# A change to a kernel

A Trainium2 kernel in raw Bass. Each change is traced through the code before it is run; then its result is given, and at the end why.

## The inputs

From the reference program:

~~~python
kernel_name = 'mk_flamingo_gated_d2_seqx_r8_72f58e'
~~~

The reference program's inputs, by name, type and shape:

~~~text
x: float32 [8, 128, 512]
ctx_4096: float32 [8, 128, 512]
mask_SxS2_bk0: bool [128, 128]
g_xattn: float32 [2]
g_ffn: float32 [2]
L0_ffn_lora_A: float32 [8, 16, 512]
L0_ffn_lora_B: float32 [8, 512, 16]
L0_ffn_W: float32 [512, 512]
L0_ffn_bias: float32 [512]
L0_ffn_lora_weights: float32 [8]
L1_xattn_w_q: float32 [512, 512]
L1_xattn_w_k: float32 [128, 512]
L1_xattn_w_v: float32 [128, 512]
L1_xattn_w_out: float32 [512, 512]
L1_ffn_A: float32 [64, 16, 512]
L1_ffn_B: float32 [64, 512, 16]
L1_ffn_Wr: float32 [64, 512]
~~~

## The kernel

This version passes the check below. Parts that the changes do not touch are left out, as marked.

~~~python
from contextlib import ExitStack
import numpy as np
import concourse.bass as bass
from concourse import mybir
F32 = mybir.dt.float32
BF16 = mybir.dt.bfloat16
F32R = mybir.dt.float32r
ALU = mybir.AluOpType
ACT = mybir.ActivationFunctionType
AX = mybir.AxisListType.X
B, S, D = 8, 128, 512
P = 128
C = D // P
PAIRS = B // 2
EPS = 1e-5
DELAYS = 9
TAKEN = -2.0 ** 127
HALF = S // 2
STAND_IN = -1.5 * 2.0 ** 127
FILL = 7
HEADS, GROUPS, DH = 32, 8, 16
HPG = HEADS // GROUPS
PAIRS_G = GROUPS // 2
VW = DH + 1
SLOTS = (0, 1, 0), (0, 0, 1)
TOP_ROW = 3 * 32
STACK = TOP_ROW + 4
EXPERTS, TOPK, RANK = 64, 16, 16
KR = EXPERTS * RANK
KC = KR // P
# ... lines 31 to 56 left out
MATS = list(transform_matrices())
def flamingo_kernel(nc, x, ctx_in, mask, mask_t, gates, w_base, lora_a, lora_b, lora_w, bias, wq, wk, wv, wo,
                    moe_a, moe_b, w_router, mats, parity, out):
    with ExitStack() as st:
        def sb(name, shape, dt=F32):
            return st.enter_context(nc.sbuf_tensor(name, shape, dt))
        def sem(name):
            return st.enter_context(nc.semaphore(name))
        def sems(name):
            return [sem(f"{name}{u}") for u in (0, 1)]
        X = sb("X", [P, B, D])
        stats = sb("stats", [P, B, 2])
        rstd = sb("rstd", [P, B])
        ident = sb("ident", [P, P])[:]
# ... lines 71 to 76 left out
        WQ = sb("WQ", [P, 2, C, D], F32R)
        WK = sb("WK", [P, 2, C, P], F32R)
        WV = sb("WV", [P, 2, C, P], F32R)
        WO = sb("WO", [P, 2, C, D], F32R)
# ... lines 81 to 90 left out
        def sb1(name, shape, dt=F32):
            return early.enter_context(nc.sbuf_tensor(name, shape, dt))
        M = sb1("M", [P, len(MATS), S])
# ... lines 94 to 97 left out
        LA = sb1("LA", [P, D])
        LB = sb1("LB", [P, D])
        lw = sb1("lw", [P, 2])
        BI = sb1("BI", [P, D])
# ... lines 102 to 118 left out
        MA = sb("MA", [P, 2, C, KR], F32R)
        MB = sb("MB", [P, 2, KC, D], F32R)
        WR = sb("WR", [P, 2, C, EXPERTS], F32R)
# ... lines 122 to 125 left out
        qst = sb("qst", [P, 2, PAIRS_G, D], F32R)
        kst = sb("kst", [P, 2, PAIRS_G, 2, S], F32R)
        vx = sb("vx", [P, 2, GROUPS, VW])
        xT3 = xT.rearrange("p u w c n -> p (u w c n)").rearrange("p (c w u n) -> p c w u n", c=C, w=2, u=2)
        att, aT = xn, xT
        ET = sb("ET", [P, 4, HPG, S])
        mx = sb("mx", [P, 2, 2, PAIRS_G, HPG])
        mT = sb("mT", [HEADS, 2, 2, S], F32R)
# ... lines 134 to 140 left out
        q_turn = nc.dram_tensor("q_turn", (P, 2, 2, HPG * S), F32, kind="Internal").ap()
        k_turn = nc.dram_tensor("k_turn", (P, 2, 2, 2 * S), F32, kind="Internal").ap()
        bank = st.enter_context(nc.psum_tensor("bank", [P, 8, D], F32))
# ... lines 144 to 166 left out
        xT_high = [sem(f"xT_high{p}") for p in range(4)]
        xT_low = [sem(f"xT_low{p}") for p in range(4)]
        y_mm = sem("y_mm")
        cT_high, cT_low, q_mm, q_high, q_low, k_mm, v_mm, k_set, k_high, k_low, v_set = (
            sem(n) for n in ("cT_high", "cT_low", "q_mm", "q_high", "q_low", "k_mm", "v_mm", "k_set", "k_high", "k_low", "v_set"))
        ones_set = sem("ones_set")
        stacked, maxima_in = sems("stacked"), sems("maxima_in")
        q_away, k_away = sem("q_away"), sem("k_away")
        score_mm, row_max, mT_mm, mT_high, mT_low = (sem(n) for n in ("score_mm", "row_max", "mT_mm", "mT_high", "mT_low"))
        less_mm, probs, av_mm = (sem(n) for n in ("less_mm", "probs", "av_mm"))
        inv_den, att_set, aT_mm, aT_high, aT_low, o_mm = (
            sem(n) for n in ("inv_den", "att_set", "aT_mm", "aT_high", "aT_low", "o_mm"))
        r_mm, h_mm, r_top, r_less, r_top2, r_less2, r_neg, r_exp, r_kept, r_sum, r_inv, gate_set = (
            sem(n) for n in ("r_mm", "h_mm", "r_top", "r_less", "r_top2", "r_less2", "r_neg", "r_exp",
                             "r_kept", "r_sum", "r_inv", "gate_set"))
        hg_set, hT_mm, hT_high, hT_low, e_mm, stored = (
            sem(n) for n in ("hg_set", "hT_mm", "hT_high", "hT_low", "e_mm", "stored"))
        staged = [(wq, WQ, None, 1.0), (wk, WK, None, 1.0), (wv, WV, None, 1.0), (wo, WO, 2, 1.0)]
        N_ATTN = len(staged)
        staged += [(w_router, WR, None, 1.0)]
        staged += [(moe_a[:, c:c + 2, :], MA[:, :, c:c + 2, :], None, 1.0) for c in range(0, C, 2)]
        staged += [(moe_b[:, c:c + 4, :], MB[:, :, c:c + 4, :], 3, 2.0) for c in range(0, KC, 4)]
        RING, LESS_RING, AV_BANK, SPARE = (0, 1, 2), (3, 4), (5, 6), 7
        STEPS = 2 * GROUPS
        AHEAD = {0: ("x", 0), 1: ("x", 1), 2: ("c", 0), 4: ("c", 1), 6: ("q", 0), 9: ("q", 1), 11: ("k", 0), 13: ("v", 1)}
        AHEAD_BANK = {("x", 0): 0, ("x", 1): 1, ("c", 0): 2, ("c", 1): 0, ("q", 0): 1, ("q", 1): 2, ("k", 0): 0, ("v", 1): 2}
        block = st.enter_context(nc.Block())
        @block.sync
        def _(sp):
            for u in (0, 1):
                for p in range(4):
                    sp.sem_inc(x_new[p][u], 1)
# ... lines 199 to 203 left out
            def both_halves(b, u):
                sp.wait_ge(cyc_out, 2 * b + 2)
                sp.dma_start(B1s[u][HALF + 1:S], B1s[u][1:HALF]).then_inc(cyc_twice[u], 16)
                sp.dma_start(B2s[u][1:HALF], B2s[u][HALF + 1:S]).then_inc(cyc_twice[u], 16)
                sp.dma_start(B2s[u][0:1], ctx_in[b, S - 1:S]).then_inc(cyc_twice[u], 16)
                sp.wait_ge(half_out, 2 * b + 2)
                sp.dma_start(C1s[u][HALF:S], C1s[u][0:HALF]).then_inc(half_twice[u], 16)
                sp.dma_start(C2s[u][0:HALF], C2s[u][HALF:S]).then_inc(half_twice[u], 16)
# ... lines 212 to 217 left out
            for u in (0, 1):
                sp.dma_start(ctx_s[:, u, :], ctx_in[u]).then_inc(ctx_ld[u], 16)
            def stack(pair, after_group):
                sp.wait_ge(q_low, 2 * pair + 2)
                sp.dma_start(q_turn, qp[:].rearrange("p w u j n -> p w u (j n)").bitcast(F32)).then_inc(q_away, 16)
                sp.wait_ge(k_low, pair + 1)
                sp.dma_start(k_turn, kp[:].rearrange("p w u e n -> p w u (e n)").bitcast(F32)).then_inc(k_away, 16)
                sp.wait_ge(q_away, 16 * pair + 16)
                for u in (0, 1):
                    if after_group:
                        after_group(u)
                    for slot, part in enumerate(SLOTS[0]):
                        sp.dma_start(qst[32 * slot:32 * slot + 32, u, :, :].bitcast(F32),
                                     q_turn.rearrange("(r p) w u n -> w u p r n", p=32)[part, u]).then_inc(stacked[u], 16)
                    if u == 0:
                        sp.wait_ge(k_away, 16 * pair + 16)
                    for slot, part in enumerate(SLOTS[1]):
                        sp.dma_start(kst[32 * slot:32 * slot + 32, u, :, :, :].rearrange("p r e n -> p r (e n)").bitcast(F32),
                                     k_turn.rearrange("(r p) w u n -> w u p r n", p=32)[part, u]).then_inc(stacked[u], 16)
            def maxima(i):
                for u in (0, 1):
                    sp.wait_ge(mT_low, 2 * i + u + 1)
                    for e in (0, 1):
                        for part in (0, 1):
                            row = TOP_ROW + 2 * e + part
                            sp.dma_start(qst[row:row + 1, u, :, :].rearrange("p r (j n) -> p (r j) n", j=HPG).bitcast(F32),
                                         mT[16 * e:16 * e + 16, u, part, :].bitcast(F32)).then_inc(maxima_in[u], 16)
            stack(0, None)
            with sp.Fori(0, PAIRS - 1) as i:
                for u in (0, 1):
                    sp.wait_ge(cT_mm[u], i + 1)
                    sp.dma_start(ctx_s[:, u, :], ctx_in[2 * i + u + 2]).then_inc(ctx_ld[u], 16)
                maxima(i)
                stack(i + 1, lambda u: sp.wait_ge(less_mm, STEPS * i + GROUPS * (u + 1)))
            maxima(PAIRS - 1)
            with sp.Fori(0, PAIRS) as i:
                for u in (0, 1):
                    sp.wait_ge(x_new[3][u], i + 2)
                    sp.dma_start(out[2 * i + u], X[:, 2 * i + u, :]).then_inc(stored, 16)
            sp.wait_ge(stored, 16 * B)
        @block.gpsimd
        def _(pool):
# ... lines 260 to 266 left out
            def inverse_std(p, b, u):
                pool.wait_ge(stats_done[p], b + 1)
                pool.wait_ge(consts_set, 5)
                g.tensor_tensor(rstd[:, bass.ds(b, 1)], stats[:, b, 1:2], neg_half[:], ALU.pow).then_inc(rstd_done[p], 1)
# ... lines 271 to 273 left out
            def split(n):
# ... lines 275 to 278 left out
                pool.dma_start(w, src).then_inc(raw_in, 16)
                scales = sum(x[2] is not None for x in staged[:n])
                pool.wait_ge(raw_in, 16 * (n + 1))
                if gate is not None:
# ... lines 283 to 320 left out
        def _(act):
            a = nc.scalar
            act.dma_start(g_in[:], gates).then_inc(gate_in, 16)
            act.dma_start(ident, mats[:, MATS.index("ID"), :]).then_inc(mats_in, 16)
            act.dma_start(mask_u8[:, 0, :], mask).then_inc(mask_in, 16)
            act.dma_start(mask_u8[:, 1, :], mask_t).then_inc(mask_in, 16)
# ... lines 327 to 334 left out
            def copy(dst, src):
                return a.activation(dst, src, ACT.Copy)
            def spectra_out(b, u, i):
                k = 4 * u
                act.wait_ge(cyc_mm, b + 1)
                copy(B1s[u][0:HALF + 1], bank[0:HALF + 1, k + 3, :]).then_inc(cyc_out, 1)
                copy(B2s[u][HALF:S], bank[HALF:S, k + 3, :]).then_inc(cyc_out, 1)
                act.wait_ge(half_mm[u], i + 1)
                copy(C1s[u][0:HALF], bank[0:HALF, k + 1, :]).then_inc(half_out, 1)
                copy(C2s[u][HALF:S], bank[HALF:S, k + 1, :]).then_inc(half_out, 1)
            def weights(b, u):
                k = 4 * u
                act.wait_ge(neg_top, b + 1)
                act.wait_ge(less8, C * b + C)
                for c in range(C):
                    a.activation(expc[:, u, c, :], bank[:, k + 0, c * S:(c + 1) * S], ACT.Exp,
                                 bias=ntop[:, u, c:c + 1]).then_inc(exp_c, 1)
                act.wait_ge(vals_sub, b + 1)
                a.activation(vals[:, u, :, :], vals[:, u, :, :], ACT.Exp).then_inc(vals_exp, 1)
            def weights_turned(b, u):
                act.wait_ge(wt_mm, b + 1)
                copy(wT[:, u, :], bank[:, 4 * u + 2, :]).then_inc(wt_out, 1)
# ... lines 357 to 371 left out
            with act.Fori(0, PAIRS) as i:
                for u in (0, 1):
                    act.wait_ge(xT_mm[1], 2 * i + u + 1)
                    copy(xT2[:, u, 0, :, :], bank[:, 4 + u, :]).then_inc(xT_high[1], 1)
            def ahead_high(pair, item, n):
                o = bank[:, AHEAD_BANK[item, n], :]
                if item == "x":
                    act.wait_ge(xT_mm[2], 2 * pair + n + 1)
                    copy(xT3[:, :, 0, n, :], o.rearrange("p (c n) -> p c n", c=C)).then_inc(xT_high[2], 1)
                elif item == "c":
                    act.wait_ge(cT_mm[n], pair + 1)
                    copy(cT[:, :, 0, n, :], o.rearrange("p (c n) -> p c n", c=C)).then_inc(cT_high, 1)
                elif item == "q":
                    act.wait_ge(q_mm, 2 * pair + n + 1)
                    for u in (0, 1):
                        copy(qp[:, 0, u, 2 * n:2 * n + 2, :],
                             o.rearrange("p (j u n) -> p j u n", j=2, u=2)[:, :, u, :]).then_inc(q_high, 1)
                elif item == "k":
                    act.wait_ge(k_set, 2 * pair + 2)
                    copy(kp[:, 0, :, :, :], kf[:]).then_inc(k_high, 1)
            def minus_maxima(i):
                for u in (0, 1):
                    act.wait_ge(mT_mm, 2 * i + u + 1)
                    a.activation(mT[:, u, 0, :], bank[0:HEADS, SPARE, 0:S], ACT.Copy, scale=-1.0).then_inc(mT_high, 1)
            def attention(i, ahead):
                minus_maxima(i)
                for s in range(STEPS):
                    if s >= 4:
                        act.wait_ge(av_mm, STEPS * i + s - 3)
                    act.wait_ge(less_mm, STEPS * i + s + 1)
                    a.activation(ET[:, s % 4, :, :], bank[:, LESS_RING[s % 2], :], ACT.Exp,
                                 scale=DH ** -0.5).then_inc(probs, 1)
                    if ahead and s in AHEAD:
                        ahead_high(i + 1, *AHEAD[s])
                    if s == 12:
                        act.wait_ge(aT_mm, 2 * i + 1)
                        copy(aT[:, 0, 0, :, :], bank[:, SPARE, :]).then_inc(aT_high, 1)
                act.wait_ge(aT_mm, 2 * i + 2)
                copy(aT[:, 1, 0, :, :], bank[:, SPARE, :]).then_inc(aT_high, 1)
            for item in AHEAD.values():
                ahead_high(0, *item)
            with act.Fori(0, PAIRS - 1) as i:
                attention(i, True)
            attention(PAIRS - 1, False)
            with act.Fori(0, PAIRS) as i:
                for u in (0, 1):
                    b = 2 * i + u
                    act.wait_ge(xT_mm[3], b + 1)
# ... lines 420 to 430 left out
        def _(dve):
            v = nc.vector
            def settle():
                v.memset(tick[:], 0.0)
            def token_stats(p, b, u):
                settle()
                v.bn_stats(bn[:, u, :], X[:, b, :]).then_inc(bn_done[p], 1)
                dve.wait_ge(bn_done[p], b + 1)
                settle()
                v.bn_aggr(mv[:, u, :], bn[:, u, :]).then_inc(mv_done[p], 1)
                dve.wait_ge(mv_done[p], b + 1)
                v.tensor_tensor(stats[:, b, :], mv[:, u, :], zero_eps[:], ALU.add).then_inc(stats_done[p], 1)
            def low(dst, whole, high):
                return v.tensor_tensor(dst, whole, high.bitcast(F32), ALU.subtract)
            def normalise(p, b, u):
                dve.wait_ge(rstd_done[p], b + 1)
                v.tensor_scalar(xn[:, u, :], X[:, b, :], stats[:, b, 0:1], rstd[:, bass.ds(b, 1)],
                                ALU.subtract, ALU.mult).then_inc(normed[p], 1)
# ... lines 449 to 458 left out
            dve.wait_ge(mats_in, 32)
            v.tensor_copy(ident_bf[:], ident).then_inc(ready_bf, 1)
            dve.wait_ge(mask_in, 48)
            v.tensor_scalar(never[:], mask_u8[:], 0.0, TAKEN, ALU.is_equal, ALU.mult).then_inc(ready_bf, 1)
            def correlation_products(b, u, i):
                k = 4 * u
                dve.wait_ge(a_mm, b + 1)
                dve.wait_ge(cyc_twice[u], 48 * i + 48)
                v.tensor_tensor(spec[u][0], bank[:, k + 2, :], B1s[u], ALU.mult).then_inc(corr_prod, 1)
                v.tensor_tensor(spec[u][1], bank[:, k + 2, :], B2s[u], ALU.mult).then_inc(corr_prod, 1)
            def pick_nine(b, u):
# ... lines 470 to 474 left out
                dve.wait_ge(top8, C * b + C)
                v.tensor_scalar(ntop[:, u, :], top9[:, u, :, 0], -1.0, None, ALU.mult).then_inc(neg_top, 1)
                for c in range(C):
                    v.match_replace(less[:, u, 0, c, 0:S], top9[:, u, c, 0:8], corr[:, c, :], TAKEN).then_inc(less8, 1)
# ... lines 479 to 488 left out
            def delay_weights(b, u):
# ... lines 490 to 493 left out
                dve.wait_ge(less9, C * b + C)
                v.tensor_scalar(kept[:, u, :, :], less[:, u, 1, :, 0:S], TAKEN, None, ALU.is_equal).then_inc(kept_mask, 1)
                dve.wait_ge(vals_exp, b + 1)
                v.reduce_sum(vsum[:, u, 0, :], vals[:, u, :, :], AX).then_inc(vals_sum, 1)
                dve.wait_ge(vals_sum, b + 1)
                v.reciprocal(vsum[:, u, 1, :], vsum[:, u, 0, :]).then_inc(inv_sum, 1)
# ... lines 500 to 505 left out
            def delay_products(b, u, i):
                k = 4 * u
                dve.wait_ge(we_mm, b + 1)
                v.tensor_tensor(spec[u][0], bank[:, k + 3, :], B1s[u], ALU.mult).then_inc(spec_prod, 1)
                v.tensor_tensor(spec[u][1], bank[:, k + 3, :], B2s[u], ALU.mult).then_inc(spec_prod, 1)
                dve.wait_ge(wo_mm, b + 1)
                dve.wait_ge(half_twice[u], 32 * i + 32)
                v.tensor_tensor(spec[u][2], bank[:, k + 1, :], C1s[u], ALU.mult).then_inc(spec_prod, 1)
                v.tensor_tensor(spec[u][3], bank[:, k + 1, :], C2s[u], ALU.mult).then_inc(spec_prod, 1)
            def add_delayed(b, u, i):
                dve.wait_ge(inv_mm, b + 1)
                v.scalar_tensor_tensor(X[:, b, :], bank[:, 4 * u, :], tg[:, 0:1], X[:, b, :],
                                       ALU.mult, ALU.add).then_inc(x_new[0][u], 1)
                dve.wait_ge(x_new[0][u], i + 2)
                token_stats(1, b, u)
            def correlate_step(b, u, i, last_steps=False):
                correlation_products(b + 1, 1 - u, i + u)
                if not last_steps:
                    normalise(0, b + 2, u)
                delay_products(b, u, i)
                pick_nine(b + 1, 1 - u)
                delay_weights(b + 1, 1 - u)
                add_delayed(b, u, i)
# ... lines 529 to 541 left out
            def turned_low(b, u):
                dve.wait_ge(xT_high[1], b + 1)
                low(xT2[:, u, 1, :, :], bank[:, 4 + u, :], xT2[:, u, 0, :, :]).then_inc(xT_low[1], 1)
            def add_feed_forward(b, u, i):
                dve.wait_ge(x_bias, b + 1)
                dve.wait_ge(y_mm, b + 1)
                v.tensor_tensor(X[:, b, :], bank[:, 6 + u, :], x_plus_bias[u], ALU.add).then_inc(x_new[1][u], 1)
                dve.wait_ge(x_new[1][u], i + 2)
                token_stats(2, b, u)
# ... lines 551 to 562 left out
            for u in (0, 1):
                v.memset(vx[:, u, :, DH:VW], 1.0).then_inc(ones_set, 1)
                for e in (0, 1):
                    rows = slice(TOP_ROW, STACK)
                    v.tensor_copy(kst[rows, u, :, e, :],
                                  par[rows, 2 + e:3 + e].unsqueeze(2).broadcast_to([4, PAIRS_G, S])).then_inc(ones_set, 1)
            def attended(b, u, half):
                m = bank[:, AV_BANK[half], 0:4 * HPG * VW].rearrange("p (h w) -> p h w", w=VW)
                dve.wait_ge(av_mm, GROUPS * b + 4 * half + 4)
                v.reciprocal(iden[:, half, :], m[:, :, DH]).then_inc(inv_den, 1)
                dve.wait_ge(inv_den, 2 * b + half + 1)
                o = att[:, u, half * 256:(half + 1) * 256].rearrange("p (h w) -> p h w", w=DH)
                v.tensor_tensor(o, m[:, :, 0:DH], iden[:, half, :].unsqueeze(2).broadcast_to([P, 4 * HPG, DH]),
                                ALU.mult).then_inc(att_set, 1)
            def attention_low(i, u):
                dve.wait_ge(aT_high, 2 * i + u + 1)
                low(aT[:, u, 1, :, :], bank[:, SPARE, :], aT[:, u, 0, :, :]).then_inc(aT_low, 1)
            def add_attention(i, u):
                b = 2 * i + u
                dve.wait_ge(o_mm, b + 1)
                v.tensor_tensor(X[:, b, :], bank[:, SPARE, :], X[:, b, :], ALU.add).then_inc(x_new[2][u], 1)
                dve.wait_ge(x_new[2][u], i + 2)
                token_stats(3, b, u)
            def ahead_low(pair, item, n):
                o = bank[:, AHEAD_BANK[item, n], :]
                if item == "x":
                    dve.wait_ge(xT_high[2], 2 * pair + n + 1)
                    low(xT3[:, :, 1, n, :], o.rearrange("p (c n) -> p c n", c=C), xT3[:, :, 0, n, :]).then_inc(xT_low[2], 1)
                elif item == "c":
                    dve.wait_ge(cT_high, 2 * pair + n + 1)
                    low(cT[:, :, 1, n, :], o.rearrange("p (c n) -> p c n", c=C), cT[:, :, 0, n, :]).then_inc(cT_low, 1)
                elif item == "q":
                    dve.wait_ge(q_high, 4 * pair + 2 * n + 2)
                    js = slice(2 * n, 2 * n + 2)
                    for u in (0, 1):
                        last = low(qp[:, 1, u, js, :], o.rearrange("p (j u n) -> p j u n", j=2, u=2)[:, :, u, :],
                                   qp[:, 0, u, js, :])
                    last.then_inc(q_low, 1)
                elif item == "k":
                    dve.wait_ge(k_mm, pair + 1)
                    for e in (0, 1):
                        v.tensor_scalar(kf[:, :, e, :], o[:, 0:2 * S].rearrange("p (u n) -> p u n", u=2), par[:, e:e + 1], None,
                                        ALU.mult).then_inc(k_set, 1)
                    values(pair, 0)
                    dve.wait_ge(k_high, pair + 1)
                    low(kp[:, 1, :, :, :], kf[:], kp[:, 0, :, :, :]).then_inc(k_low, 1)
            def values(pair, u):
                dve.wait_ge(v_mm, 2 * pair + u + 1)
                v.tensor_copy(vx[:, u, :, 0:DH], bank[:, AHEAD_BANK["kv"[u], u], (2 + u) * S:(3 + u) * S]
                              .rearrange("p (g w) -> p g w", w=DH)).then_inc(v_set, 1)
            def row_maxima(b, u):
                for n in range(8):
                    half, r = n // 4, n % 4
                    dve.wait_ge(score_mm, 8 * b + n + 1)
                    v.reduce_max(mx[:, u, :, r, 2 * half:2 * half + 2].rearrange("p e j -> p j e"),
                                 bank[:, RING[n % 3], :].rearrange("p (j e s) -> p j e s", j=2, e=2), AX).then_inc(row_max, 1)
            def maxima_low(b, u):
                dve.wait_ge(mT_high, b + 1)
                v.scalar_tensor_tensor(mT[:, u, 1, :], bank[0:HEADS, SPARE, 0:S], -1.0, mT[:, u, 0, :].bitcast(F32),
                                       ALU.mult, ALU.subtract).then_inc(mT_low, 1)
            def attention(i, ahead):
                row_maxima(2 * i, 0)
                maxima_low(2 * i, 0)
                if ahead:
                    for u in (0, 1):
                        normalise(2, 2 * i + 2 + u, u)
                row_maxima(2 * i + 1, 1)
                maxima_low(2 * i + 1, 1)
                for s in range(STEPS):
                    if ahead and s in AHEAD:
                        ahead_low(i + 1, *AHEAD[s])
                    if s in (5, 9, 13):
                        attended(2 * i + s // 13, s // 13, (s - 5) // 4 % 2)
                    if s == 12:
                        attention_low(i, 0)
                    if s == 15:
                        add_attention(i, 0)
                attended(2 * i + 1, 1, 1)
                if ahead:
                    values(i + 1, 1)
                attention_low(i, 1)
                add_attention(i, 1)
            for u in (0, 1):
                normalise(2, u, u)
            for item in AHEAD.values():
                ahead_low(0, *item)
            values(0, 1)
            with dve.Fori(0, PAIRS - 1) as i:
                attention(i, True)
            attention(PAIRS - 1, False)
            def choose_experts(b, u):
                s = bank[:, 4 * u + 1, 0:EXPERTS]
                dve.wait_ge(r_mm, b + 1)
                settle()
                v.max(rt[:, u, 0, :], s).then_inc(r_top, 1)
                dve.wait_ge(r_top, b + 1)
                v.tensor_scalar(rs[:, u, 0:1], rt[:, u, 0, 0:1], -1.0, None, ALU.mult).then_inc(r_neg, 1)
                v.match_replace(rl[:, u, 0, :], rt[:, u, 0, :], s, TAKEN).then_inc(r_less, 1)
                dve.wait_ge(r_less, b + 1)
# ... lines 662 to 670 left out
                dve.wait_ge(r_kept, b + 1)
                v.reduce_sum(rs[:, u, 1:2], rk[:, u, :], AX).then_inc(r_sum, 1)
                dve.wait_ge(r_sum, b + 1)
                v.reciprocal(rs[:, u, 2:3], rs[:, u, 1:2]).then_inc(r_inv, 1)
                dve.wait_ge(r_inv, b + 1)
                v.tensor_scalar(G[:, u, :], rk[:, u, :], rs[:, u, 2:3], None, ALU.mult).then_inc(gate_set, 1)
                dve.wait_ge(gate_set, b + 1)
                for q in (0, 1):
# ... lines 679 to 683 left out
            with dve.Fori(0, PAIRS) as i:
                for u in (0, 1):
                    normalise(3, 2 * i + u, u)
                for u in (0, 1):
                    dve.wait_ge(xT_high[3], 2 * i + u + 1)
                    low(xT[:, u, 1, :, :], bank[:, 4 * u, :], xT[:, u, 0, :, :]).then_inc(xT_low[3], 1)
                for u in (0, 1):
                    choose_experts(2 * i + u, u)
# ... lines 692 to 700 left out
        def _(pe):
            t = nc.tensor
            def mm(o, l, r, start=True, stop=True):
                return t.matmul(o, l, r, start=start, stop=stop)
            def mm3(o, l, r, start=True, stop=True):
                mm(o, l[0], r[0], start, False)
                mm(o, l[0], r[1], False, False)
                return mm(o, l[1], r[0], False, stop)
            def transposes(o, src):
                for c in range(C):
                    last = t.transpose(o[:, c * P:(c + 1) * P], src[:, c * P:(c + 1) * P], ident)
                return last
            pe.wait_ge(mats_in, 32)
            def spectra(b, u, i, read=None):
                k, c_in = 4 * u, ctx_s[:, u, :]
                pe.wait_ge(ctx_ld[u], 16 * i + 16)
                if read is not None:
                    pe.wait_ge(spec_prod, read)
                mm(bank[:, k + 3, :], mat["FA"], c_in).then_inc(cyc_mm, 1)
                mm(bank[:, k + 1, :], mat["FL"], c_in).then_inc(half_mm[u], 1)
                pe.wait_ge(normed[0], b + 1)
                mm(bank[:, k + 2, :], mat["FA"], xn[:, u, :]).then_inc(a_mm, 1)
            def correlate(b, u, i):
                pe.wait_ge(x_new[0][u], i + 1)
                pe.wait_ge(corr_prod, 2 * b + 2)
                for c in range(C):
                    cs = slice(c * P, (c + 1) * P)
                    mm(bank[:, 4 * u, cs], spec[u][0][:, cs], mat["G1"], stop=False)
                    last = mm(bank[:, 4 * u, cs], spec[u][1][:, cs], mat["G2"], start=False)
                last.then_inc(corr_mm, 1)
            def weight_spectra(b, u):
                k = 4 * u
                pe.wait_ge(w_built, C * b + C)
                for c in range(C):
                    last = t.transpose(bank[:, k + 2, c * P:(c + 1) * P], wts[:, u, c, :], ident)
                last.then_inc(wt_mm, 1)
                pe.wait_ge(cyc_out, 2 * b + 2)
                pe.wait_ge(half_out, 2 * b + 2)
                pe.wait_ge(wt_out, b + 1)
                mm(bank[:, k + 3, :], mat["FA"], wT[:, u, :]).then_inc(we_mm, 1)
                mm(bank[:, k + 1, :], mat["FO"], wT[:, u, :]).then_inc(wo_mm, 1)
            def delayed_sum(b, u):
                for n, name in enumerate(("H1", "H2", "J1", "J2")):
                    pe.wait_ge(spec_prod, 4 * b + n + 1)
                    last = mm(bank[:, 4 * u, :], mat[name], spec[u][n], start=n == 0, stop=n == 3)
                last.then_inc(inv_mm, 1)
            def correlate_step(b, u, i, last_steps=False):
                weight_spectra(b, u)
                correlate(b + 1, 1 - u, i + u)
                if not last_steps:
                    spectra(b + 2, u, i + 1, read=4 * b + 4)
                delayed_sum(b, u)
# ... lines 753 to 766 left out
            def turned(b, u):
                pe.wait_ge(normed[1], b + 1)
                transposes(bank[:, 4 + u, :], xn[:, u, :]).then_inc(xT_mm[1], 1)
            def feed_forward(b, u, i):
                pe.wait_ge(x_new[1][u], i + 1)
                pe.wait_ge(xT_low[1], b + 1)
                for c in range(C):
                    last = mm3(bank[:, 6 + u, :], [xT2[:, u, w, c, :] for w in (0, 1)],
                               [W0p[:, w, c, :] for w in (0, 1)], c == 0, c == C - 1)
                last.then_inc(y_mm, 1)
            pe.wait_ge(x_new[0][1], PAIRS + 1)
            turned(0, 0)
# ... lines 779 to 784 left out
            feed_forward(B - 2, 0, PAIRS - 1)
            feed_forward(B - 1, 1, PAIRS - 1)
            pe.wait_ge(raw_split, N_ATTN)
            pe.wait_ge(ready_bf, 2)
            pe.wait_ge(ones_set, 6)
            attn_rows = slice(0, STACK)
            def ahead_mm(pair, item, n):
                o = bank[:, AHEAD_BANK[item, n], :]
                if item == "x":
                    pe.wait_ge(normed[2], 2 * pair + n + 1)
                    transposes(o, xn[:, n, :]).then_inc(xT_mm[2], 1)
                elif item == "c":
                    pe.wait_ge(ctx_ld[n], 16 * pair + 16 * PAIRS + 16)
                    if n == 1:
                        pe.wait_ge(xT_low[2], 2 * pair + 1)
                    transposes(o, ctx_s[:, n, :]).then_inc(cT_mm[n], 1)
                elif item == "q":
                    pe.wait_ge(xT_low[2], 2 * pair + 2)
                    if n == 1:
                        pe.wait_ge(cT_low, 2 * pair + 1)
                    for j in (0, 1):
                        js = slice((2 * n + j) * P, (2 * n + j + 1) * P)
                        for c in range(C):
                            last = mm3(o[:, j * 2 * S:(j + 1) * 2 * S], [WQ[:, w, c, js] for w in (0, 1)],
                                       [xT3[:, c, w, :, :] for w in (0, 1)], c == 0, c == C - 1)
                    last.then_inc(q_mm, 1)
                elif item == "k":
                    pe.wait_ge(cT_low, 2 * pair + 2)
                    values_mm(o, 0)
                    for c in range(C):
                        last = mm3(o[:, 0:2 * S], [WK[:, w, c, :] for w in (0, 1)], [cT[:, c, w, :, :] for w in (0, 1)],
                                   c == 0, c == C - 1)
                    last.then_inc(k_mm, 1)
                elif item == "v":
                    pe.wait_ge(q_low, 2 * pair + 2)
                    values_mm(o, 1)
            def values_mm(o, u):
                for c in range(C):
                    last = mm3(o[:, (2 + u) * S:(3 + u) * S], [cT[:, c, w, u, :] for w in (0, 1)],
                               [WV[:, w, c, :] for w in (0, 1)], c == 0, c == C - 1)
                last.then_inc(v_mm, 1)
            def scores_for_max(i, u):
                b = 2 * i + u
                pe.wait_ge(stacked[u], 16 * 6 * i + 16 * 6)
                if u == 0:
                    pe.wait_ge(v_set, b + 2)
                for n in range(8):
                    half, r = n // 4, n % 4
                    o = bank[:, RING[n % 3], :]
                    if n >= 3:
                        pe.wait_ge(row_max, 8 * b + n - 2)
                    elif u == 1:
                        pe.wait_ge(row_max, 8 * b)
                    mm(o, ident_bf[:], never[:, 0, :].unsqueeze(1).broadcast_to([P, 4, S]), stop=False)
                    for jl in (0, 1):
                        j = 2 * half + jl
                        last = mm(o[:, jl * 256:(jl + 1) * 256], qst[0:TOP_ROW, u, r, j * P:(j + 1) * P],
                                  kst[0:TOP_ROW, u, r, :, :], False, jl == 1)
                    last.then_inc(score_mm, 1)
            def turned_maxima(i, u):
                b = 2 * i + u
                if u == 0:
                    pe.wait_ge(x_new[2][1], i + 1)
                else:
                    pe.wait_ge(mT_low, b)
                pe.wait_ge(row_max, 8 * b + 8)
                t.transpose(bank[0:HEADS, SPARE, 0:S], mx[:, u, :, :, :].rearrange("p e r j -> p (e r j)"), ident).then_inc(mT_mm, 1)
            def scores_less_max(i, s):
                u, g = s // GROUPS, s % GROUPS
                o = bank[:, LESS_RING[s % 2], :]
                if g == 0:
                    pe.wait_ge(maxima_in[u], 64 * i + 64)
                if s >= 2:
                    pe.wait_ge(probs, STEPS * i + s - 1)
                mm(o, ident_bf[:], never[:, 1, :].unsqueeze(1).broadcast_to([P, HPG, S]), stop=False)
                mm(o, kst[attn_rows, u, g // 2, g % 2, :], qst[attn_rows, u, g // 2, :], False, True).then_inc(less_mm, 1)
            def attend(i, s):
                u, g = s // GROUPS, s % GROUPS
                if u == 1 and g % 4 == 0:
                    pe.wait_ge(att_set, 4 * i + 1 + g // 4)
                pe.wait_ge(probs, STEPS * i + s + 1)
                for j in range(HPG):
                    at = (g % 4 * HPG + j) * VW
                    last = mm(bank[:, AV_BANK[g // 4], at:at + VW], ET[:, s % 4, j, :], vx[:, u, g, :])
                last.then_inc(av_mm, 1)
            def turned_attention(i, u):
                pe.wait_ge(att_set, 4 * i + 2 * u + 2)
                if u == 0:
                    pe.wait_ge(mT_low, 2 * i + 2)
                else:
                    pe.wait_ge(x_new[2][0], i + 2)
                transposes(bank[:, SPARE, :], att[:, u, :]).then_inc(aT_mm, 1)
            def output_projection(i, u):
                pe.wait_ge(aT_low, 2 * i + u + 1)
                for c in range(C):
                    last = mm3(bank[:, SPARE, :], [aT[:, u, w, c, :] for w in (0, 1)], [WO[:, w, c, :] for w in (0, 1)],
                               c == 0, c == C - 1)
                last.then_inc(o_mm, 1)
            def attention(i, ahead):
                for u in (0, 1):
                    scores_for_max(i, u)
                    turned_maxima(i, u)
                for s in range(STEPS):
                    scores_less_max(i, s)
                    if s >= 2:
                        attend(i, s - 2)
                    if ahead and s in AHEAD:
                        ahead_mm(i + 1, *AHEAD[s])
                    if s == 11:
                        turned_attention(i, 0)
                    if s == 14:
                        output_projection(i, 0)
                attend(i, STEPS - 2)
                attend(i, STEPS - 1)
                turned_attention(i, 1)
                output_projection(i, 1)
            for item in AHEAD.values():
                ahead_mm(0, *item)
            with pe.Fori(0, PAIRS - 1) as i:
                attention(i, True)
            attention(PAIRS - 1, False)
            pe.wait_ge(raw_split, len(staged))
            with pe.Fori(0, PAIRS) as i:
                for u in (0, 1):
                    b = 2 * i + u
# ... lines 910 to 912 left out
                for u in (0, 1):
                    b, k = 2 * i + u, 4 * u
                    pe.wait_ge(xT_low[3], b + 1)
                    x_parts = [[xT[:, u, w, c, :] for w in (0, 1)] for c in range(C)]
                    for c in range(C):
                        last = mm3(bank[:, k + 1, 0:EXPERTS], x_parts[c], [WR[:, w, c, :] for w in (0, 1)], c == 0, c == C - 1)
                    last.then_inc(r_mm, 1)
                    for q in (0, 1):
                        for c in range(C):
                            last = mm3(bank[:, k + 2 + q, :], x_parts[c], [MA[:, w, c, q * D:(q + 1) * D] for w in (0, 1)],
                                       c == 0, c == C - 1)
                        last.then_inc(h_mm, 1)
                for u in (0, 1):
                    b, k = 2 * i + u, 4 * u
# ... lines 927 to 930 left out
                for u in (0, 1):
                    b, k = 2 * i + u, 4 * u
                    for c in range(KC):
                        if c % C == 0:
                            pe.wait_ge(hT_low, 2 * b + c // C + 1)
                        last = mm3(bank[:, k + 2, :], [hT[u][:, w, c, :] for w in (0, 1)], [MB[:, w, c, :] for w in (0, 1)],
                                   c == 0, c == KC - 1)
                    last.then_inc(e_mm, 1)
def kernel(x, ctx_4096, mask_SxS2_bk0, g_xattn, g_ffn, L0_ffn_lora_A, L0_ffn_lora_B, L0_ffn_W, L0_ffn_bias,
           L0_ffn_lora_weights, L1_xattn_w_q, L1_xattn_w_k, L1_xattn_w_v, L1_xattn_w_out, L1_ffn_A, L1_ffn_B,
# ... lines 941 to 943 left out
    def rows_by_chunk(w):
        return w.reshape(-1, P, w.shape[-1]).transpose(1, 0, 2)
# ... lines 946 to 968 left out
    for name, a in arrays.items():
        a = np.ascontiguousarray(a)
        ins[f"in_{name}"] = a
        args.append(nc.dram_tensor(f"in_{name}", a.shape, mybir.dt.from_np(a.dtype), kind="ExternalInput").ap())
    out = nc.dram_tensor("out", (B, S, D), F32, kind="ExternalOutput").ap()
# ... lines 974 to 977 left out
~~~

## The check

Each version is built for the chip and then run in the instruction-level simulator with its race detector on. The run must end, and the outputs must be finite and agree with the reference within bounds. A version can fail by a data race, a semaphore race, a deadlock, NaN or inf, wrong values, a read of memory that it has not written, or a refusal by the build. The simulator fills memory that was never written with NaN and refuses most reads of bytes that still belong to an earlier tile.

## Change 1, to the kernel above

~~~diff
--- before.py
+++ after.py
@@ -186,10 +186,16 @@
         staged += [(w_router, WR, None, 1.0)]
         staged += [(moe_a[:, c:c + 2, :], MA[:, :, c:c + 2, :], None, 1.0) for c in range(0, C, 2)]
         staged += [(moe_b[:, c:c + 4, :], MB[:, :, c:c + 4, :], 3, 2.0) for c in range(0, KC, 4)]
-        RING, LESS_RING, AV_BANK, SPARE = (0, 1, 2), (3, 4), (5, 6), 7
+        RING, INPUT_BANK, LESS_RING, AV_BANK, SPARE = (0, 1), 2, (3, 4), (5, 6), 7
+        TURNED_MAX = INPUT_BANK, SPARE
         STEPS = 2 * GROUPS
-        AHEAD = {0: ("x", 0), 1: ("x", 1), 2: ("c", 0), 4: ("c", 1), 6: ("q", 0), 9: ("q", 1), 11: ("k", 0), 13: ("v", 1)}
-        AHEAD_BANK = {("x", 0): 0, ("x", 1): 1, ("c", 0): 2, ("c", 1): 0, ("q", 0): 1, ("q", 1): 2, ("k", 0): 0, ("v", 1): 2}
+        MAX_BANKS = 8
+        MAX_FIRST = 4
+        MAX_STEPS = 0, 1
+        MAX_TURN = 3
+        AHEAD = {1: ("x", 0), 3: ("x", 1), 4: ("c", 0), 6: ("c", 1), 7: ("q", 0), 9: ("q", 1), 11: ("k", 0), 13: ("v", 1)}
+        AHEAD_BANK = {("x", 0): INPUT_BANK, ("x", 1): INPUT_BANK, ("c", 0): INPUT_BANK, ("c", 1): INPUT_BANK,
+                      ("q", 0): RING[0], ("q", 1): RING[1], ("k", 0): INPUT_BANK, ("v", 1): RING[1]}
         block = st.enter_context(nc.Block())
         @block.sync
         def _(sp):
@@ -234,22 +240,23 @@
                     for slot, part in enumerate(SLOTS[1]):
                         sp.dma_start(kst[32 * slot:32 * slot + 32, u, :, :, :].rearrange("p r e n -> p r (e n)").bitcast(F32),
                                      k_turn.rearrange("(r p) w u n -> w u p r n", p=32)[part, u]).then_inc(stacked[u], 16)
-            def maxima(i):
-                for u in (0, 1):
-                    sp.wait_ge(mT_low, 2 * i + u + 1)
-                    for e in (0, 1):
-                        for part in (0, 1):
-                            row = TOP_ROW + 2 * e + part
-                            sp.dma_start(qst[row:row + 1, u, :, :].rearrange("p r (j n) -> p (r j) n", j=HPG).bitcast(F32),
-                                         mT[16 * e:16 * e + 16, u, part, :].bitcast(F32)).then_inc(maxima_in[u], 16)
+            def maxima(i, u):
+                sp.wait_ge(mT_low, 2 * i + u + 1)
+                for e in (0, 1):
+                    for part in (0, 1):
+                        row = TOP_ROW + 2 * e + part
+                        sp.dma_start(qst[row:row + 1, u, :, :].rearrange("p r (j n) -> p (r j) n", j=HPG).bitcast(F32),
+                                     mT[16 * e:16 * e + 16, u, part, :].bitcast(F32)).then_inc(maxima_in[u], 16)
             stack(0, None)
+            maxima(0, 0)
             with sp.Fori(0, PAIRS - 1) as i:
                 for u in (0, 1):
                     sp.wait_ge(cT_mm[u], i + 1)
                     sp.dma_start(ctx_s[:, u, :], ctx_in[2 * i + u + 2]).then_inc(ctx_ld[u], 16)
-                maxima(i)
+                maxima(i, 1)
                 stack(i + 1, lambda u: sp.wait_ge(less_mm, STEPS * i + GROUPS * (u + 1)))
-            maxima(PAIRS - 1)
+                maxima(i + 1, 0)
+            maxima(PAIRS - 1, 1)
             with sp.Fori(0, PAIRS) as i:
                 for u in (0, 1):
                     sp.wait_ge(x_new[3][u], i + 2)
@@ -389,18 +396,18 @@
                 elif item == "k":
                     act.wait_ge(k_set, 2 * pair + 2)
                     copy(kp[:, 0, :, :, :], kf[:]).then_inc(k_high, 1)
-            def minus_maxima(i):
-                for u in (0, 1):
-                    act.wait_ge(mT_mm, 2 * i + u + 1)
-                    a.activation(mT[:, u, 0, :], bank[0:HEADS, SPARE, 0:S], ACT.Copy, scale=-1.0).then_inc(mT_high, 1)
+            def minus_maxima(i, u):
+                act.wait_ge(mT_mm, 2 * i + u + 1)
+                a.activation(mT[:, u, 0, :], bank[0:HEADS, TURNED_MAX[u], 0:S], ACT.Copy, scale=-1.0).then_inc(mT_high, 1)
             def attention(i, ahead):
-                minus_maxima(i)
                 for s in range(STEPS):
                     if s >= 4:
                         act.wait_ge(av_mm, STEPS * i + s - 3)
                     act.wait_ge(less_mm, STEPS * i + s + 1)
                     a.activation(ET[:, s % 4, :, :], bank[:, LESS_RING[s % 2], :], ACT.Exp,
                                  scale=DH ** -0.5).then_inc(probs, 1)
+                    if s == MAX_TURN:
+                        minus_maxima(i, 1)
                     if ahead and s in AHEAD:
                         ahead_high(i + 1, *AHEAD[s])
                     if s == 12:
@@ -408,8 +415,11 @@
                         copy(aT[:, 0, 0, :, :], bank[:, SPARE, :]).then_inc(aT_high, 1)
                 act.wait_ge(aT_mm, 2 * i + 2)
                 copy(aT[:, 1, 0, :, :], bank[:, SPARE, :]).then_inc(aT_high, 1)
+                if ahead:
+                    minus_maxima(i + 1, 0)
             for item in AHEAD.values():
                 ahead_high(0, *item)
+            minus_maxima(0, 0)
             with act.Fori(0, PAIRS - 1) as i:
                 attention(i, True)
             attention(PAIRS - 1, False)
@@ -582,7 +592,8 @@
                 dve.wait_ge(o_mm, b + 1)
                 v.tensor_tensor(X[:, b, :], bank[:, SPARE, :], X[:, b, :], ALU.add).then_inc(x_new[2][u], 1)
                 dve.wait_ge(x_new[2][u], i + 2)
-                token_stats(3, b, u)
+                if u == 0:
+                    token_stats(3, b, u)
             def ahead_low(pair, item, n):
                 o = bank[:, AHEAD_BANK[item, n], :]
                 if item == "x":
@@ -610,25 +621,26 @@
                 dve.wait_ge(v_mm, 2 * pair + u + 1)
                 v.tensor_copy(vx[:, u, :, 0:DH], bank[:, AHEAD_BANK["kv"[u], u], (2 + u) * S:(3 + u) * S]
                               .rearrange("p (g w) -> p g w", w=DH)).then_inc(v_set, 1)
-            def row_maxima(b, u):
-                for n in range(8):
+            def row_maxima(b, u, banks):
+                for n in banks:
                     half, r = n // 4, n % 4
-                    dve.wait_ge(score_mm, 8 * b + n + 1)
+                    dve.wait_ge(score_mm, MAX_BANKS * b + n + 1)
                     v.reduce_max(mx[:, u, :, r, 2 * half:2 * half + 2].rearrange("p e j -> p j e"),
-                                 bank[:, RING[n % 3], :].rearrange("p (j e s) -> p j e s", j=2, e=2), AX).then_inc(row_max, 1)
+                                 bank[:, RING[n % 2], :].rearrange("p (j e s) -> p j e s", j=2, e=2), AX).then_inc(row_max, 1)
             def maxima_low(b, u):
                 dve.wait_ge(mT_high, b + 1)
-                v.scalar_tensor_tensor(mT[:, u, 1, :], bank[0:HEADS, SPARE, 0:S], -1.0, mT[:, u, 0, :].bitcast(F32),
+                v.scalar_tensor_tensor(mT[:, u, 1, :], bank[0:HEADS, TURNED_MAX[u], 0:S], -1.0, mT[:, u, 0, :].bitcast(F32),
                                        ALU.mult, ALU.subtract).then_inc(mT_low, 1)
             def attention(i, ahead):
-                row_maxima(2 * i, 0)
-                maxima_low(2 * i, 0)
+                row_maxima(2 * i + 1, 1, range(MAX_FIRST))
                 if ahead:
                     for u in (0, 1):
                         normalise(2, 2 * i + 2 + u, u)
-                row_maxima(2 * i + 1, 1)
-                maxima_low(2 * i + 1, 1)
                 for s in range(STEPS):
+                    if s in MAX_STEPS:
+                        row_maxima(2 * i + 1, 1, range(MAX_FIRST + 2 * s, MAX_FIRST + 2 * s + 2))
+                    if s == MAX_TURN:
+                        maxima_low(2 * i + 1, 1)
                     if ahead and s in AHEAD:
                         ahead_low(i + 1, *AHEAD[s])
                     if s in (5, 9, 13):
@@ -640,13 +652,21 @@
                 attended(2 * i + 1, 1, 1)
                 if ahead:
                     values(i + 1, 1)
+                    row_maxima(2 * i + 2, 0, (0, 1))
                 attention_low(i, 1)
+                if ahead:
+                    row_maxima(2 * i + 2, 0, range(2, MAX_BANKS))
                 add_attention(i, 1)
+                if ahead:
+                    maxima_low(2 * i + 2, 0)
+                token_stats(3, 2 * i + 1, 1)
             for u in (0, 1):
                 normalise(2, u, u)
             for item in AHEAD.values():
                 ahead_low(0, *item)
             values(0, 1)
+            row_maxima(0, 0, range(MAX_BANKS))
+            maxima_low(0, 0)
             with dve.Fori(0, PAIRS - 1) as i:
                 attention(i, True)
             attention(PAIRS - 1, False)
@@ -788,20 +808,24 @@
             pe.wait_ge(ready_bf, 2)
             pe.wait_ge(ones_set, 6)
             attn_rows = slice(0, STACK)
-            def ahead_mm(pair, item, n):
+            def ahead_mm(pair, item, n, after_maxima=None):
                 o = bank[:, AHEAD_BANK[item, n], :]
                 if item == "x":
                     pe.wait_ge(normed[2], 2 * pair + n + 1)
+                    if n == 1:
+                        pe.wait_ge(xT_low[2], 2 * pair + 1)
+                    elif after_maxima is not None:
+                        pe.wait_ge(mT_low, after_maxima)
                     transposes(o, xn[:, n, :]).then_inc(xT_mm[2], 1)
                 elif item == "c":
                     pe.wait_ge(ctx_ld[n], 16 * pair + 16 * PAIRS + 16)
-                    if n == 1:
-                        pe.wait_ge(xT_low[2], 2 * pair + 1)
+                    if n == 0:
+                        pe.wait_ge(xT_low[2], 2 * pair + 2)
+                    else:
+                        pe.wait_ge(cT_low, 2 * pair + 1)
                     transposes(o, ctx_s[:, n, :]).then_inc(cT_mm[n], 1)
                 elif item == "q":
                     pe.wait_ge(xT_low[2], 2 * pair + 2)
-                    if n == 1:
-                        pe.wait_ge(cT_low, 2 * pair + 1)
                     for j in (0, 1):
                         js = slice((2 * n + j) * P, (2 * n + j + 1) * P)
                         for c in range(C):
@@ -823,18 +847,19 @@
                     last = mm3(o[:, (2 + u) * S:(3 + u) * S], [cT[:, c, w, u, :] for w in (0, 1)],
                                [WV[:, w, c, :] for w in (0, 1)], c == 0, c == C - 1)
                 last.then_inc(v_mm, 1)
-            def scores_for_max(i, u):
+            def scores_for_max(i, u, banks):
                 b = 2 * i + u
-                pe.wait_ge(stacked[u], 16 * 6 * i + 16 * 6)
-                if u == 0:
-                    pe.wait_ge(v_set, b + 2)
-                for n in range(8):
+                for n in banks:
                     half, r = n // 4, n % 4
-                    o = bank[:, RING[n % 3], :]
-                    if n >= 3:
-                        pe.wait_ge(row_max, 8 * b + n - 2)
+                    o = bank[:, RING[n % 2], :]
+                    if n == 0:
+                        pe.wait_ge(stacked[u], 16 * 6 * i + 16 * 6)
+                    if n == 1 and u == 0:
+                        pe.wait_ge(v_set, b + 2)
+                    if n >= 2:
+                        pe.wait_ge(row_max, MAX_BANKS * b + n - 1)
                     elif u == 1:
-                        pe.wait_ge(row_max, 8 * b)
+                        pe.wait_ge(row_max, MAX_BANKS * b)
                     mm(o, ident_bf[:], never[:, 0, :].unsqueeze(1).broadcast_to([P, 4, S]), stop=False)
                     for jl in (0, 1):
                         j = 2 * half + jl
@@ -843,12 +868,11 @@
                     last.then_inc(score_mm, 1)
             def turned_maxima(i, u):
                 b = 2 * i + u
-                if u == 0:
+                if u == 1:
                     pe.wait_ge(x_new[2][1], i + 1)
-                else:
-                    pe.wait_ge(mT_low, b)
-                pe.wait_ge(row_max, 8 * b + 8)
-                t.transpose(bank[0:HEADS, SPARE, 0:S], mx[:, u, :, :, :].rearrange("p e r j -> p (e r j)"), ident).then_inc(mT_mm, 1)
+                pe.wait_ge(row_max, MAX_BANKS * b + MAX_BANKS)
+                t.transpose(bank[0:HEADS, TURNED_MAX[u], 0:S],
+                            mx[:, u, :, :, :].rearrange("p e r j -> p (e r j)"), ident).then_inc(mT_mm, 1)
             def scores_less_max(i, s):
                 u, g = s // GROUPS, s % GROUPS
                 o = bank[:, LESS_RING[s % 2], :]
@@ -874,32 +898,47 @@
                 else:
                     pe.wait_ge(x_new[2][0], i + 2)
                 transposes(bank[:, SPARE, :], att[:, u, :]).then_inc(aT_mm, 1)
-            def output_projection(i, u):
+            def output_projection(i, u, chunks=range(C)):
                 pe.wait_ge(aT_low, 2 * i + u + 1)
-                for c in range(C):
+                for c in chunks:
                     last = mm3(bank[:, SPARE, :], [aT[:, u, w, c, :] for w in (0, 1)], [WO[:, w, c, :] for w in (0, 1)],
                                c == 0, c == C - 1)
-                last.then_inc(o_mm, 1)
+                if C - 1 in chunks:
+                    last.then_inc(o_mm, 1)
             def attention(i, ahead):
-                for u in (0, 1):
-                    scores_for_max(i, u)
-                    turned_maxima(i, u)
+                scores_for_max(i, 1, range(MAX_FIRST))
                 for s in range(STEPS):
+                    if s in MAX_STEPS:
+                        scores_for_max(i, 1, range(MAX_FIRST + 2 * s, MAX_FIRST + 2 * s + 2))
                     scores_less_max(i, s)
                     if s >= 2:
                         attend(i, s - 2)
+                    if s == MAX_TURN:
+                        turned_maxima(i, 1)
                     if ahead and s in AHEAD:
-                        ahead_mm(i + 1, *AHEAD[s])
+                        ahead_mm(i + 1, *AHEAD[s], after_maxima=2 * i + 1)
                     if s == 11:
                         turned_attention(i, 0)
                     if s == 14:
                         output_projection(i, 0)
                 attend(i, STEPS - 2)
                 attend(i, STEPS - 1)
+                if ahead:
+                    scores_for_max(i + 1, 0, (0, 1))
                 turned_attention(i, 1)
-                output_projection(i, 1)
+                if ahead:
+                    scores_for_max(i + 1, 0, (2, 3))
+                output_projection(i, 1, range(C // 2))
+                if ahead:
+                    scores_for_max(i + 1, 0, (4, 5))
+                output_projection(i, 1, range(C // 2, C))
+                if ahead:
+                    scores_for_max(i + 1, 0, (6, 7))
+                    turned_maxima(i + 1, 0)
             for item in AHEAD.values():
                 ahead_mm(0, *item)
+            scores_for_max(0, 0, range(MAX_BANKS))
+            turned_maxima(0, 0)
             with pe.Fori(0, PAIRS - 1) as i:
                 attention(i, True)
             attention(PAIRS - 1, False)
~~~

### Trace

1. Hunks in order.
 - Constants: RING shrinks to banks 0, 1. Bank 2 becomes INPUT_BANK, and TURNED_MAX is (2, 7). AHEAD steps and banks move: x0, x1, c0, c1, k0 go to bank 2, q0 to bank 0, q1 and v1 to bank 1.
 - SP: `maxima(i, u)` is split per half, with (0,0) before the loop and (i+1,0) at the end of each trip.
 - ACT: `minus_maxima(i, u)`, u=1 at s=3, and u=0 of the next pair at the tail (semaphores mT_mm, mT_high).
 - DVE: `token_stats(3, ...)` for u=1 moves behind `maxima_low`. `row_maxima` takes bank lists and a ring of 2 (row_max, score_mm).
 - PE `ahead_mm`: new waits on xT_low[2], mT_low and cT_low; the cT_low wait on q1 is gone.
 - PE `scores_for_max` and `turned_maxima`: waits rearranged, and u=0 writes bank 2.
 - PE `output_projection` is split in chunks, with scores of the next pair interleaved.

2. Bank 2 through one set of inputs, pair 0. x0 waits `normed[2]` >= 1. ACT copies, then DVE `low` waits xT_high[2] >= 1 and raises xT_low[2] to 1. x1 waits xT_low[2] >= 1, c0 waits 2, c1 waits cT_low >= 1, k0 waits cT_low >= 2. Each wait is on the DVE read, which itself followed the ACT read, so every rewrite of bank 2 follows both readers. For pair p the counts are 2p+1, 2p+2, 2p+1, 2p+2, which match two increments a pair.

3. Who reads bank 2 after k0? DVE's two `tensor_scalar` (k_set) and `values(pair, 0)`. The next writer is `turned_maxima(pair, 0)`. Before it, `scores_for_max` at n=1 waits `v_set, b + 2`, with b=2·pair. That is both values of this pair, and DVE issues the k_set reads ahead of them in its strict FIFO. Then `row_max` >= 8b+8 is also required. Closed.

4. Who reads bank 2 after `turned_maxima(i, 0)`? ACT `minus_maxima`, then DVE `maxima_low`, which makes mT_low 2i+1. x0 of the next pair waits `pe.wait_ge(mT_low, after_maxima)` with 2i+1. For i=0 that is 1, raised in the prologue; for i=1 it is 3, raised at the tail of trip 0. In the prologue x0 has no such wait. Its earlier users in the printed lines are layer 0's a_mm and wt_mm in bank 2, read before wt_out, which PE waits for in `weight_spectra`, and corr_prod, which PE waits for in `correlate`. Closed for the printed lines.

5. Banks 0 and 1. `scores_for_max` at n>=2 waits row_max >= 8b+n-1: n=2 needs 8b+1, the read of n=0 in the same bank; n=7 needs 8b+6, the read of n=5. For u=1, n=0 and 1 wait 8b, all of u=0's reads. For u=0, n=0 writes bank 0, whose last user was q0. Its readers end at q_low, and v1 waited q_low >= 2·pair+2 earlier on PE. n=1 writes bank 1, last read by `values(pair, 1)`, covered by `v_set >= b + 2`. q0 at s=7 overwrites bank 0 after scores n=6. PE's `turned_maxima(i, 1)` at s=3 already waited row_max 8b+8. q1 at s=9 likewise, so the dropped cT_low wait protected only bank 2's old role. v1 waits q_low before reusing bank 1.

6. Bank 7. `turned_maxima(i, 1)` waits x_new[2][1] >= i+1. The semaphore starts at 1 and pair i-1's `add_attention` makes it i+1, so the previous projection has been read. `turned_attention(i, 0)` at s=11 waits mT_low 2i+2, after `maxima_low(2i+1, 1)`. `turned_attention(i, 1)` waits x_new[2][0] >= i+2. The split projection runs with start at c=0 and stop at c=3. The scores between the halves use other banks, and the Trainium skill's PSUM page limits what a first matmul clears to its own bank, so the partial sum survives. `o_mm` is raised once, since C-1=3 lies only in the second chunk.

7. Does the loop head deadlock? PE issues scores n=0..3 of (i,1); DVE begins with `row_maxima(2i+1, 1, range(4))`, which matches. At s=0 PE scores 4, 5 need row_max 8b+3, 8b+4, and those are met. PE `scores_less_max(i,0)` needs maxima_in[0] >= 64i+64. SP's `maxima(i, 0)` ran after mT_low 2i+1, at four DMAs of 16 each. At s=1 the scores 6, 7 need DVE's n=4, 5. x0 follows on PE, and DVE does its n=6, 7 before `ahead_low` x0. At s=3 PE does turned maxima then x1; ACT does Exp, minus_maxima, x1; DVE does maxima_low, x1. The orders agree.

8. Later steps, pair 0. c0 at s=4 needs ctx_ld for the next pair: SP loads it at the top of the trip on cT_mm[u] >= i+1, which happened a pair earlier. DVE s=5 needs av_mm 16i+4, attended by PE at s=5. At s=8 PE needs maxima_in[1] >= 64i+64: SP `maxima(i, 1)` needs mT_low 2i+2, reached at DVE's s=3. At s=9 DVE's q1 precedes av_mm 16i+8; PE does both at s=9. No cycle appears.

9. Tail of trip 0. PE n=0 needs stacked[0] >= 192. SP `stack(1)` needs q_low 4, k_low 2 and less_mm 8, all met by s=11 work. n=1 needs v_set 4: DVE does `attended(1,1,1)` (av_mm 16) then `values(1,1)`. DVE reads n=0, 1, then `attention_low(0,1)` waits aT_high 2; PE issued `turned_attention(0,1)` after n=1 and ACT copies it. PE n=2, 3 need row_max 17, 18, given by the two reads (b=2). The first half of the projection needs aT_low 2. Meanwhile DVE reads n=2.., PE n=4, 5 need 19, 20, and n=6, 7 need 21, 22. `turned_maxima(1,0)` needs 24. DVE `add_attention` needs o_mm 2, issued before n=6. `maxima_low` needs mT_high 3, from ACT's tail. SP then runs `maxima(1, 0)` on mT_low 3. Consistent; trip 2 has the same shape, and the last pair skips all `ahead` parts on every engine.

10. SBUF reuse. `att` is xn: x1 now transposes xn[:,1] at s=3, while att[:,1] is first written at DVE's s=13 and att[:,0] at s=5, after xT_high. mT[:,0] is rewritten by ACT after mT_mm 2i+3, which follows PE's wait on maxima_in[0], hence the DMA read. mT[:,1] is rewritten at s=3 after maxima_in[1] of pair i-1 was waited for at s=8. mx is rewritten by DVE after mT_high of the earlier transpose. ET slots 0..3 at s<4: the removed head `minus_maxima` also ordered ACT behind PE, but `act.wait_ge(less_mm, ...)` of the new pair still follows the old attends on PE.

11. qst, kst and q_turn. `stack(i+1)` for u waits less_mm 16i+8(u+1), so every less-max and max read of that half is past. Maxima rows 96..99 of (i+1,0) are written after that wait, while the early max scores read only rows 0..95. q_turn is overwritten after q_low of the new pair, which PE reaches after waiting stacked[1] at the loop head. Could the early increments of stacked[0] or maxima_in[0] meet an older wait? Each new batch starts only after PE passed the old wait, so no.

12. vx: `values(i+1, 0)` runs after k_mm, past attend(i,9), so vx[:,0] has no reader left; vx[:,1] is written after av_mm 16i+16. `token_stats` for u=1 still follows the x_new[2][1] wait and runs for the last pair too, so rstd for layer 3 gets all eight counts in order.

13. New operands: bank 2 rows 0..31 in place of bank 7, same shapes and engines, legal for PE write, ACT read and DVE read. choose_experts and other omitted parts are untouched by the diff.

14. Nothing remains open. The riskiest new access is the transposed maxima in bank 2 between k0 and x0, closed by `v_set, b + 2` on one side and `mT_low, after_maxima` on the other. The forecast is a pass.

Verdict before the run: it passes the check (chance of passing: 90 in 100).

### Result

The version passed the check.

## Why change 1 passed

A near version failed with a data race:

~~~text
RaceCondition: Single-core race (core 0)
WRITE(vx) without proper synchronization with prior op READ(vx) which is PE instruction #636, but this WRITE is only synchronized with PE instructions through #630.
Prior Instruction I-2737 :  PE Matmult out=[dt.float32@bank_set+3123:[[4096, 128], [1, 17]]] in=[dt.float32@vx_set+204:[[272, 128], [1, 17]], dt.float32@ET_set+384:[[2048, 128], [1, 128]]] start_tensor_calc=True stop_tensor_calc=True tile_size=(128, 128) tile_position=(0, 0)  update:S[av_mm]++1
[cut]
~~~

From that version to this one:

~~~diff
--- before.py
+++ after.py
@@ -649,9 +649,8 @@
                         attention_low(i, 0)
                     if s == 15:
-                        if ahead:
-                            values(i + 1, 1)
                         add_attention(i, 0)
                 attended(2 * i + 1, 1, 1)
                 if ahead:
+                    values(i + 1, 1)
                     row_maxima(2 * i + 2, 0, (0, 1))
                 attention_low(i, 1)
@@ -856,6 +855,6 @@
                     if n == 0:
                         pe.wait_ge(stacked[u], 16 * 6 * i + 16 * 6)
-                        if u == 0:
-                            pe.wait_ge(v_set, b + 2)
+                    if n == 1 and u == 0:
+                        pe.wait_ge(v_set, b + 2)
                     if n >= 2:
                         pe.wait_ge(row_max, MAX_BANKS * b + n - 1)
~~~

The place that could break most easily is `vx[:, 1]`, rewritten for the next pair while the current pair's last attends still read it. `values` waits only on `v_mm`, and that increment shows that the new values exist, not that the old ones have been used. PE issues item v1 at s=13, after `attend(i, 11)`; attends 12 to 15 come later.

The passing version calls `values(i + 1, 1)` after `attended(2 * i + 1, 1, 1)`, whose `dve.wait_ge(av_mm, GROUPS * b + 4 * half + 4)` asks for 16i+16, every attend of the pair. The parent kernel has the same order.

The near version called it at s=15, when DVE had waited only for `av_mm` 16i+12 and `v_mm`. Its message names a PE read at `vx_set+204`: 136 + 4·17, so u=1, g=4, s=12. The output offset 3123 is 6·512 + 3·17, bank 6, j=3. From the last `v_mm` matmul to that read are two less-max matmuls and four attend matmuls, six in all, which fits #630 and #636.

The rule comes from the code and the message: a rewrite by another engine needs a wait that covers the last reader. For bank 2, `mT_low, after_maxima` and `v_set, b + 2` do the same job.

On a chip. No chip run of this version is shown, and a pass in the simulator leaves that open.

The trace in hindsight. The forecast was right. Step 12 decided it: "vx[:,1] is written after av_mm 16i+16" is exactly the order that the near version lacked, though the step gave it one clause and the last step ranked bank 2 as riskier. The recounts hold: 192 for `stacked[0]`, `v_set` 4, `row_max` 17 to 22 and 24, `mT_high` 3 in step 9; `av_mm` 16i+4 and 16i+8 in step 8. Step 4 limited its view of bank 2 before the prologue to printed lines; the pass settles that doubt for the simulator only.

To carry over. When a single-buffered operand's refill moves within a software pipeline, check that the writer has waited for the last reader's count (here `av_mm` 16i+16), since a wait on the producer (`v_mm`) does not cover readers issued after it.
